# A change to a kernel

A Trainium2 kernel in raw Bass. Each change is traced through the code before it is run; then its result is given, and at the end why.

## The inputs

From the reference program:

~~~python
kernel_name = 'mk_metaformer_d1_conv_nchw256_r4_eb007f'
~~~

The reference program's inputs, by name, type and shape:

~~~text
x: float32 [2, 64, 16, 16]
L0_conv_w_qk: float32 [128, 64]
L0_conv_g_qk: float32 [128]
L0_conv_b_qk: float32 [128]
L0_conv_m_qk: float32 [128]
L0_conv_v_qk: float32 [128]
L0_conv_w_v: float32 [64, 64]
L0_conv_g_v: float32 [64]
L0_conv_b_v: float32 [64]
L0_conv_m_v: float32 [64]
L0_conv_v_v: float32 [64]
L0_conv_w_p: float32 [64, 64]
L0_conv_g_p: float32 [64]
L0_conv_b_p: float32 [64]
L0_conv_m_p: float32 [64]
L0_conv_v_p: float32 [64]
L0_ffn_Wr: float32 [64, 8]
L0_ffn_br: float32 [8]
L0_ffn_ln_g: float32 [8, 64]
L0_ffn_ln_b: float32 [8, 64]
L0_ffn_W1: float32 [8, 64, 256]
L0_ffn_b1: float32 [8, 256]
L0_ffn_W2: float32 [8, 256, 64]
L0_ffn_b2: float32 [8, 64]
~~~

## The kernel

This version passes the check below. Parts that the changes do not touch are left out, as marked.

~~~python
from contextlib import ExitStack
import numpy as np
import concourse.bass as bass
from concourse import mybir
F32 = mybir.dt.float32
F32R = mybir.dt.float32r
BF16 = mybir.dt.bfloat16
U32 = mybir.dt.uint32
ALU = mybir.AluOpType
ACT = mybir.ActivationFunctionType
AX = mybir.AxisListType
P = 128
B, C, N = 2, 64, 256
HEADS, HD = 8, 8
AREAS = 4
T = N // AREAS
HALVES = 2
NH = N // HALVES
AH = AREAS // HALVES
HP = HEADS // 2
HQ = HEADS // 2
Q = P // 4
E, HID = 8, 256
CH = E * HID // P
CE = HID // P
EP = E // 2
EPS_BN, EPS_C, EPS_T = 1e-5, 1e-6, 1e-5
CENTER = N
MEAN_B = CENTER + P
IDENT = 0
MEAN_D = IDENT + P
HMASK = MEAN_D + 1
IOTA = HMASK + HQ
QSCALE = IOTA + E
NCONST = QSCALE + 8
CENTER_D = 3
GAMMA, BETA, MEAN, VAR = 0, 4, 8, 12
LNG = 16
LNB = LNG + EP
B1 = LNB + EP
BR = B1 + CH
WR = BR + E
NPAR = WR + E
WARM = 6
def chunk(p, k, i):
    return (p + i * EP) * CE + k
def bias_col(p, k, i):
    return (p * CE + k) * 2 + i
def metaformer(nc, x_split, consts, params, wqkv, wproj, w1, w2, out):
    ctx = ExitStack()
    with ctx:
        def sb(name, shape, dt=F32):
            return ctx.enter_context(nc.sbuf_tensor(name, shape, dt))
        def sem(name):
            return ctx.enter_context(nc.semaphore(name))
        xs = sb("xs", [P, N + P + B])
        cst = sb("cst", [P, NCONST])
        par = sb("par", [P, NPAR])
        wq = sb("wq", [P, 4, P])
        wp = sb("wp", [C, P + C])
        wpr = sb("wpr", [C, P])
        wps = sb("wps", [P, 2, P])
        w1s = sb("w1s", [P, EP * HID])
        w2s = sb("w2s", [P, CH, C])
        warm = sb("warm", [P, P], BF16)
# ... lines 66 to 69 left out
        rstd = sb("rstd", [P, HALVES, B])
# ... lines 71 to 76 left out
        kmask = sb("kmask", [P, AREAS, HQ, T])
# ... lines 78 to 80 left out
        bnr = sb("bnr", [P, 4])
# ... lines 82 to 97 left out
        var2 = sb("var2", [P, HALVES, 2, B])
        rstd2 = sb("rstd2", [P, HALVES, 2, B])
        xn2 = sb("xn2", [P, HALVES, B * NH])
        lgs = sb("lgs", [P, HALVES, B, E])
        lg = sb("lg", [P, HALVES, B, E])
        top = sb("top", [P, HALVES, B, 8])
# ... lines 104 to 107 left out
        eq = sb("eq", [P, HALVES, 2, B, E])
        eqs = sb("eqs", [P, HALVES, 2, B, E])
        gate = sb("gate", [P, HALVES, 2, B, E])
        gsm = sb("gsm", [E, HALVES, B * NH])
        gates = sb("gates", [P, HALVES, EP, 2, B * NH])
        xe = sb("xe", [P, HALVES, EP, B * NH])
        hg = sb("hg", [P, HALVES * EP, CE, 2, B * NH])
        res = sb("res", [P, HALVES, NH])
        tiny = sb("tiny", [P, 1])
        two = [ctx.enter_context(nc.psum_tensor(f"two{i}", [P, 2, 512], F32)) for i in range(4)]
        bank = [two[i // 2][:, i % 2, :] for i in range(8)]
        XC = [bank[7], bank[6]]
        VARB = [bank[5], bank[4]]
        RB = [bank[3], bank[2]]
        QP = [bank[0], bank[4]]
        KP = [bank[1], bank[5]]
        VP = [bank[7], bank[6]]
        S = [two[0], two[1]]
        PT = [bank[0], bank[1]]
        OT = [bank[4], bank[5]]
        MISC = bank[7]
        XC2 = two[3]
        ROUT = [two[1], two[3]]
        AT = [0, 2 * P]
        RB2 = [bank[4][:, 0:B * NH].rearrange("p (b n) -> p b n", b=B), two[3][:, :, 0:NH]]
        GATE = [bank[4], bank[7]]
        H = [[bank[0], bank[1]], [bank[2], bank[3]]]
        FIN = [bank[4], bank[5]]
        ident = cst[:, IDENT:IDENT + P]
        (l_xs, l_cst, l_par, l_wq, l_wp, l_w1, l_w2) = (
            sem("l_" + n) for n in ("xs", "cst", "par", "wq", "wp", "w1", "w2"))
        stored = sem("stored")
        (p_xc, p_var, p_rb, p_q, p_k, p_v, p_pt, p_s, p_t, p_o, p_rz, p_wps, p_xc2, p_var2,
         p_rb2, p_lg, p_gate, p_h, p_fin) = (sem("p_" + n) for n in (
            "xc", "var", "rb", "q", "k", "v", "ptot", "s", "t", "o", "rz", "wps", "xc2",
            "var2", "rb2", "lg", "gate", "h", "fin"))
        (a_sq, a_ks, a_qs, a_kaff, a_q, a_v, a_wps, a_p, a_pt, a_rzs, a_sq2, a_th, a_g) = (sem("a_" + n) for n in (
            "sq", "ks", "qs", "kaff", "q", "v", "wps", "prob", "probT", "rzs", "sq2", "tanh", "gelu"))
        (v_xc, v_vare, v_xn, v_bn, v_kr, v_qr, v_kmask, v_ptot, v_max, v_sub, v_sum, v_rz, v_on, v_var2,
         v_xn2, v_lg, v_top, v_eq, v_eqs, v_gate, v_gsm, v_res) = (
            sem("v_" + n) for n in (
                "xc", "vare", "xn", "bn", "kr", "qr", "kmask", "ptot", "max", "sub", "sum", "rz", "on",
                "var2", "xn2", "lg", "top", "eq", "eqs", "gate", "gsm", "res"))
        (xc2_ready, wpr_ready, rzw_ready) = (sem(n) for n in ("xc2_ready", "wpr_ready", "rzw_ready"))
        xe_ready = [sem(f"xe_ready{n}") for n in range(HALVES * EP)]
        gate_landed = [sem(f"gate_landed{n}") for n in range(HALVES * EP)]
        gated = [[sem(f"gated{n}_{k}") for k in range(CE)] for n in range(HALVES * EP)]
        (g_warm, g_neg, g_zero, g_rstd, g_bnr, g_kmask, g_rstd2) = (
            sem("g_" + n) for n in (
                "warm", "neg", "zero", "rstd", "bnr", "kmask", "rstd2"))
        block = ctx.enter_context(nc.Block())
        @block.sync
        def _(sp):
            sp.dma_start(xs[:, :], x_split).then_inc(l_xs, 16)
            sp.dma_start(par[:, :], params).then_inc(l_par, 16)
            sp.dma_start(wq[:, :, :], wqkv).then_inc(l_wq, 16)
            sp.dma_start(cst[:, :], consts).then_inc(l_cst, 16)
            sp.dma_start(wp[:, :], wproj).then_inc(l_wp, 16)
            sp.dma_start(w1s[:, :], w1).then_inc(l_w1, 16)
            sp.dma_start(w2s[:, :, :], w2).then_inc(l_w2, 16)
            for f in range(HALVES):
                sp.wait_ge(v_gsm, f + 1)
                for p in range(EP):
                    for i in range(2):
                        e = p + i * EP
                        sp.dma_start(gates[:, f, p, i, :], gsm[e:e + 1, f, None, :].broadcast_to((1, P, B * NH)))\
                            .then_inc(gate_landed[f * EP + p], 16)
            for f in range(HALVES):
                sp.wait_ge(v_res, f + 1)
                sp.dma_start(out[:, f * NH:(f + 1) * NH], res[:, f, :]).then_inc(stored, 16)
            sp.wait_ge(stored, 16 * HALVES)
        @block.gpsimd
        def _(pool):
            def zeros():
                pool.memset(warm[:, :], 0.0).then_inc(g_warm, 1)
                pool.memset(neghalf[:, :], -0.5).then_inc(g_neg, 1)
                pool.memset(vblk[:, :, :, :, :], 0.0).then_inc(g_zero, 1)
            def bn_inverse():
                pool.wait_ge(g_neg, 1)
                pool.wait_ge(v_bn, 1)
                pool.tensor_tensor(bnr[:, :], bnv[:, :], neghalf[:, :], ALU.pow)\
                    .then_inc(g_bnr, 1)
            def norm1(f):
                pool.wait_ge(v_vare, f + 1)
                pool.tensor_tensor(rstd[:, f], vare[:, f], neghalf[:, 0:B], ALU.pow)\
                    .then_inc(g_rstd, 1)
            def norm2(f, i):
                pool.wait_ge(v_var2, 2 * f + i + 1)
                pool.tensor_tensor(rstd2[:, f, i], var2[:, f, i],
                                   neghalf[:, 0:B], ALU.pow).then_inc(g_rstd2, 1)
            def k_masked(a):
                pool.wait_ge(l_cst, 16)
                pool.wait_ge(a_kaff, 1)
                pool.tensor_tensor(
                    kmask[:, a], kaff[:, None, a - AH, :].broadcast_to((P, HQ, T)),
                    cst[:, HMASK:HMASK + HQ, None].broadcast_to((P, HQ, T)), ALU.mult)\
                    .then_inc(g_kmask, 1)
            def expert_input(f, p):
                pool.wait_ge(v_xn2, f + 1)
                pool.tensor_scalar(xe[:, f, p, :], xn2[:, f, :], par[:, LNG + p:LNG + p + 1],
                                   par[:, LNB + p:LNB + p + 1], ALU.mult, ALU.add)\
                    .then_inc(xe_ready[f * EP + p], 1)
            def hidden_gated(f, p, k):
                n = f * EP + p
                pool.wait_ge(gate_landed[n], 32)
                pool.wait_ge(a_g, 2 * CE * n + 2 * (k + 1))
                pool.tensor_tensor(hg[:, n, k], hg[:, n, k], gates[:, f, p], ALU.mult).then_inc(gated[n][k], 1)
            zeros()
            bn_inverse()
            norm1(0)
            norm1(1)
            k_masked(2)
            k_masked(3)
            norm2(0, 0)
            norm2(0, 1)
            expert_input(0, 1)
            expert_input(0, 3)
            expert_input(0, 2)
            norm2(1, 0)
            norm2(1, 1)
            hidden_gated(0, 0, 1)
            hidden_gated(0, 1, 0)
            hidden_gated(0, 3, 1)
            hidden_gated(1, 0, 0)
            hidden_gated(1, 0, 1)
            hidden_gated(1, 2, 1)
            hidden_gated(1, 3, 1)
            hidden_gated(1, 3, 0)
        @block.scalar
        def _(act):
            def exp_table():
                act.wait_ge(g_warm, 1)
                act.activation(tiny[:, :], warm[:, 0:1], ACT.Exp)
            def squares1(f):
# ... lines 242 to 245 left out
            def k_out(f):
                act.wait_ge(p_k, f + 1)
                act.wait_ge(v_bn, 5)
                act.activation(ks[:, f * NH:(f + 1) * NH], KP[f][:, 0:NH], ACT.Copy, scale=bnst[:, 1:2])\
                    .then_inc(a_ks, 1)
            def q_out(f):
                act.wait_ge(p_q, f + 1)
# ... lines 253 to 298 left out
            def squares2(f):
                act.wait_ge(p_xc2, f + 1)
                act.wait_ge(v_ptot, 2)
                act.activation(sq2[:, f], XC2[:, :, 0:NH],
                               ACT.Square, bias=cpt[:, 0:1]).then_inc(a_sq2, 1)
            def tanh(f):
                act.wait_ge(v_top, 5 * f + 5)
                act.activation(th[:, f, :], dif[:, f, :], ACT.Tanh, scale=0.5).then_inc(a_th, 1)
            def gelu(f, p):
                n = f * EP + p
                act.wait_ge(p_h, n + 1)
                for k in range(CE):
                    for i in range(2):
                        c = bias_col(p, k, i)
                        act.activation(hg[:, n, k, i, :], H[n % 2][i][:, k * B * NH:(k + 1) * B * NH],
                                       ACT.Gelu, bias=par[:, B1 + c:B1 + c + 1]).then_inc(a_g, 1)
            def centred2(f):
                act.wait_ge(p_xc2, f + 1)
                act.activation(xc2[:, f], XC2[:, :, 0:NH], ACT.Identity,
                               bias=cpt[:, 0:1]).then_inc(xc2_ready, 1)
            def gelu_table():
                act.activation(tiny[:, :], warm[:, 0:1], ACT.Gelu)
# ... lines 321 to 360 left out
        def _(dve):
# ... lines 362 to 405 left out
            def k_masked(a):
                dve.wait_ge(v_kr, a // AH + 1)
                dve.scalar_tensor_tensor(
                    out=kmask[:, a], in0=kr[:, None, a * T:(a + 1) * T].broadcast_to((P, HQ, T)),
                    scalar=bnst[:, 5:6], in1=cst[:, HMASK:HMASK + HQ, None].broadcast_to((P, HQ, T)),
                    op0=ALU.add, op1=ALU.mult).then_inc(v_kmask, 1)
# ... lines 412 to 439 left out
            def normalise(f):
                dve.wait_ge(p_o, AH * (f + 1))
                dve.wait_ge(a_rzs, f + 1)
                dve.tensor_tensor(on[:, f, :], OT[f][:, 0:NH], rzs[:, f, :], ALU.mult).then_inc(v_on, 1)
            def variance2(f):
                dve.wait_ge(p_var2, f + 1)
                dve.tensor_scalar(var2[:, f, 0, :, None], ROUT[f][:, :, AT[f]:AT[f] + 1], 1.0 + EPS_T, EPS_T * EPS_T,
                                  ALU.mult, ALU.add).then_inc(v_var2, 1)
                dve.tensor_scalar(var2[:, f, 1, :, None], ROUT[f][:, :, AT[f]:AT[f] + 1], EPS_T, None, ALU.add)\
                    .then_inc(v_var2, 1)
            def normed2(f):
                dve.wait_ge(p_rb2, f + 1)
                dve.wait_ge(xc2_ready, f + 1)
                dve.tensor_tensor(xn2[:, f, :].rearrange("p (b n) -> p b n", b=B), xc2[:, f],
                                  RB2[f], ALU.mult).then_inc(v_xn2, 1)
            def router1(f):
                dve.wait_ge(p_lg, f + 1)
                dve.wait_ge(g_rstd2, 2 * f + 2)
                dve.tensor_tensor(lgs[:, f], ROUT[f][:, :, AT[f] + 64:AT[f] + 64 + E],
                                  rstd2[:, f, 1, :, None].broadcast_to((P, B, E)), ALU.mult)\
                    .then_inc(v_lg, 1)
            def router2(f):
                dve.wait_ge(v_lg, 2 * f + 1)
                dve.tensor_tensor(lg[:, f], lgs[:, f], par[:, None, BR:BR + E].broadcast_to((P, B, E)),
                                  ALU.add).then_inc(v_lg, 1)
            def router3(f):
                dve.wait_ge(v_lg, 2 * f + 2)
                for b in range(B):
                    dve.max(top[:, f, b, :], lg[:, f, b, :]).then_inc(v_top, 1)
# ... lines 469 to 480 left out
            def gate_parts(f):
                dve.wait_ge(v_eq, 2 * f + 2)
                dve.tensor_tensor(eqs[:, f, 0], eq[:, f, 0], eq[:, f, 1], ALU.add).then_inc(v_eqs, 1)
                dve.tensor_tensor(eqs[:, f, 1], eq[:, f, 0], eq[:, f, 1], ALU.subtract).then_inc(v_eqs, 1)
            def gates_made(f):
                dve.wait_ge(a_th, f + 1)
                dve.wait_ge(v_eqs, 2 * f + 2)
                for b in range(B):
                    dve.scalar_tensor_tensor(out=gate[:, f, 0, b, :], in0=eqs[:, f, 1, b, :], scalar=th[:, f, b:b + 1],
                                             in1=eqs[:, f, 0, b, :], op0=ALU.mult, op1=ALU.add)\
                        .then_inc(v_gate, 1)
            def gates_turned(f):
                dve.wait_ge(p_gate, f + 1)
                dve.tensor_scalar(gsm[:, f, :], GATE[f][0:E, 2 * P:2 * P + B * NH], 0.5, None, ALU.mult).then_inc(v_gsm, 1)
            def expert_input(f, p):
                dve.wait_ge(v_xn2, f + 1)
                dve.tensor_scalar(xe[:, f, p, :], xn2[:, f, :], par[:, LNG + p:LNG + p + 1],
                                  par[:, LNB + p:LNB + p + 1], ALU.mult, ALU.add)\
                    .then_inc(xe_ready[f * EP + p], 1)
            def hidden_gated(f, p, k):
                n = f * EP + p
                dve.wait_ge(gate_landed[n], 32)
                dve.wait_ge(a_g, 2 * CE * n + 2 * (k + 1))
                dve.tensor_tensor(hg[:, n, k], hg[:, n, k], gates[:, f, p], ALU.mult).then_inc(gated[n][k], 1)
            def result(f):
                dve.wait_ge(p_fin, f + 1)
                dve.scalar_tensor_tensor(out=res[:, f, :], in0=FIN[f][:, 0:NH], scalar=ptot[:, 0:1],
                                         in1=xs[:, f * NH:(f + 1) * NH], op0=ALU.add, op1=ALU.add)\
                    .then_inc(v_res, 1)
            def projected_shift():
                dve.wait_ge(p_pt, 1)
# ... lines 512 to 546 left out
            prob_sum(3)
            prob_inverse(1)
            variance2(0)
            prob_spread(1)
            normed2(0)
            normalise(1)
            expert_input(0, 0)
            router1(0)
            router2(0)
            router3(0)
            router4(0)
            router5(0)
            gate_parts(0)
            variance2(1)
            gates_made(0)
            gates_turned(0)
            router1(1)
            router2(1)
            router3(1)
            router4(1)
            normed2(1)
            router5(1)
            expert_input(1, 1)
            expert_input(1, 0)
            gate_parts(1)
            expert_input(1, 2)
            gates_made(1)
            hidden_gated(0, 0, 0)
            expert_input(1, 3)
            hidden_gated(0, 1, 1)
            gates_turned(1)
            hidden_gated(0, 2, 1)
            hidden_gated(0, 2, 0)
            hidden_gated(0, 3, 0)
            hidden_gated(1, 1, 1)
            hidden_gated(1, 1, 0)
            hidden_gated(1, 2, 0)
            result(0)
            result(1)
        @block.tensor
        def _(pe):
            def fill(scratch):
                pe.matmul(scratch[:, :], warm[:, :], warm[:, 0:1].broadcast_to((P, 512)), start=True, stop=True)
            def warm_up():
                pe.wait_ge(g_warm, 1)
                for _ in range(WARM):
                    fill(bank[0])
            def fill_idle():
                pe.wait_ge(a_ks, 2)
                fill(bank[5])
            def centre1(f):
                pe.wait_ge(l_xs, 16)
                pe.matmul(XC[f][:, 0:NH], xs[:, CENTER:CENTER + P], xs[:, f * NH:(f + 1) * NH],
                          start=True, stop=True).then_inc(p_xc, 1)
            def var1_rows(f):
                pe.wait_ge(a_sq, f + 1)
                pe.matmul(VARB[f][:, 0:B], sq[:, f * NH:(f + 1) * NH], xs[:, MEAN_B:MEAN_B + B],
                          start=True, stop=True).then_inc(p_var, 1)
            def spread1(f):
                pe.wait_ge(l_cst, 16)
                pe.wait_ge(g_rstd, f + 1)
                for b in range(B):
                    mm = pe.matmul(RB[f][b * C:(b + 1) * C, 0:NH], rstd[:, f, b:b + 1].broadcast_to((P, C)),
# ... lines 610 to 632 left out
            def scores(a):
                pe.wait_ge(a_q, a // AH + 1)
                if a < 2:
                    pe.wait_ge(v_kmask, a + 1)
                    pe.wait_ge(a_ks, 1)
                else:
                    pe.wait_ge(g_kmask, a - 1)
                    pe.wait_ge(v_xn, 2)
                    pe.wait_ge(v_kr, 2)
                cols = slice((a % AH) * HQ * T, (a % AH + 1) * HQ * T)
                for g in range(2):
                    for b in range(B):
                        rows = slice(b * C + g * Q, b * C + (g + 1) * Q)
                        mm = pe.matmul(S[a // AH][b * C:(b + 1) * C, g, cols], qaff[rows, a * T:(a + 1) * T],
                                       kmask[rows, a].rearrange("p h j -> p (h j)"), start=True, stop=True)
                mm.then_inc(p_s, 1)
            def turn(a):
                pe.wait_ge(a_p, a + 1)
                if a < 2:
                    pe.wait_ge(v_sub, 2)
                else:
                    pe.wait_ge(a_pt, a - 1)
                for h in range(HP):
                    mm = pe.transpose(PT[a % 2][:, h * P:(h + 1) * P], prob[:, a % 2, h * P:(h + 1) * P], ident)
                mm.then_inc(p_t, 1)
            def attend(a):
                f, i = a // AH, a % AH
                pe.wait_ge(a_pt, a + 1)
                pe.wait_ge(a_v, 2 * AH * (f + 1))
                pe.wait_ge(a_ks, 2)
                if a == 0:
                    pe.wait_ge(a_qs, 2)
                for s in range(2):
                    for b in range(B):
                        for q in range(2):
                            rows = slice(b * C + q * Q, b * C + (q + 1) * Q)
                            mm = pe.matmul(OT[f][rows, i * T:(i + 1) * T], vblk[:, a, b, 2 * q + s, :],
                                           probT[:, a % 2, 2 * q + s, b * T:(b + 1) * T], start=(s == 0), stop=(s == 1))
                mm.then_inc(p_o, 1)
            def inverse_rows(f):
                pe.wait_ge(rzw_ready, f + 1)
                if f == 0:
                    pe.wait_ge(a_qs, 2)
                else:
                    pe.wait_ge(a_ks, 2)
                for i in range(AH):
                    for b in range(B):
                        rows = slice(b * C, (b + 1) * C)
                        mm = pe.matmul(OT[f][rows, 2 * P + i * T:2 * P + (i + 1) * T],
                                       rzw[rows, AH * f + i].rearrange("p h r -> p (h r)"), ident[rows, rows],
                                       start=True, stop=True)
                mm.then_inc(p_rz, 1)
            def scale_wp():
                pe.wait_ge(wpr_ready, 1)
                pe.wait_ge(l_cst, 16)
                pe.wait_ge(l_wq, 16)
                pe.wait_ge(a_v, 2 * AH)
                pe.matmul(MISC[:, 0:P], wpr[:, :], wq[0:C, CENTER_D, :], start=True, stop=True)
                pe.matmul(MISC[:, P:2 * P], wpr[:, :], ident[0:C, None, 0:C].broadcast_to((C, 2, C)),
                          start=True, stop=True).then_inc(p_wps, 1)
            def shift_of_v():
                pe.wait_ge(v_bn, 5)
                pe.wait_ge(a_wps, 1)
                pe.matmul(MISC[:, 384:385], wps[0:C, 1, :], bnst[0:C, 6:7], start=True, stop=True)
                pe.matmul(MISC[:, 386:387], wps[0:C, 0, :], bnst[0:C, 6:7], start=True, stop=False)
                pe.matmul(MISC[:, 386:387], wq[0:C, CENTER_D, :], bnst[0:C, 7:8], start=False, stop=True)\
                    .then_inc(p_pt, 1)
            def centre_residual(f):
                pe.wait_ge(v_ptot, 2)
                if f == 0:
                    pe.wait_ge(a_v, 2 * AH * HALVES)
                else:
                    pe.wait_ge(xc2_ready, 1)
                    pe.wait_ge(a_sq2, 1)
                for b in range(B):
                    rows = slice(b * C, (b + 1) * C)
                    pe.matmul(XC2[:, b, 0:NH], wq[rows, CENTER_D, :], xs[rows, f * NH:(f + 1) * NH],
                              start=True, stop=False)
            def centre_projected(f):
                pe.wait_ge(a_wps, 1)
                pe.wait_ge(v_on, f + 1)
                for b in range(B):
                    rows = slice(b * C, (b + 1) * C)
                    mm = pe.matmul(XC2[:, b, 0:NH], wps[rows, 0, :], on[rows, f, :], start=False, stop=True)
                mm.then_inc(p_xc2, 1)
            def var2_rows(f):
                pe.wait_ge(a_sq2, f + 1)
                if f == 0:
                    pe.wait_ge(v_sub, AREAS)
                else:
                    pe.wait_ge(xc2_ready, 2)
                for b in range(B):
                    rows = slice(b * C, (b + 1) * C)
                    mm = pe.matmul(ROUT[f][:, b, AT[f]:AT[f] + 1], sq2[rows, f, b, :], cst[rows, MEAN_D:MEAN_D + 1],
                                   start=True, stop=True)
                mm.then_inc(p_var2, 1)
            def spread2(f):
                pe.wait_ge(g_rstd2, 2 * f + 1)
                pe.wait_ge(xc2_ready, f + 1)
                if f == 1:
                    pe.wait_ge(v_lg, 3)
                for b in range(B):
                    mm = pe.transpose(RB2[f][:, b, :],
                                      rstd2[:, f, 0, b:b + 1].broadcast_to((P, P)), ident)
                mm.then_inc(p_rb2, 1)
            def logits(f):
                pe.wait_ge(xc2_ready, f + 1)
                pe.wait_ge(v_var2, 2 * f + 2)
                for b in range(B):
                    rows = slice(b * C, (b + 1) * C)
                    mm = pe.matmul(ROUT[f][:, b, AT[f] + 64:AT[f] + 64 + E], xc2[rows, f, b, :],
                                   par[rows, WR:WR + E], start=True, stop=True)
                mm.then_inc(p_lg, 1)
            def gate_rows(f):
                pe.wait_ge(v_gate, 2 * f + 2)
                pe.wait_ge(v_xn2, f + 1)
                for b in range(B):
                    mm = pe.transpose(GATE[f][0:E, 2 * P + b * NH:2 * P + (b + 1) * NH], gate[:, f, 0, b, :], ident)
                mm.then_inc(p_gate, 1)
            def hidden(f, p):
                n = f * EP + p
                pe.wait_ge(xe_ready[n], 1)
                if n == 0:
                    pe.wait_ge(l_w1, 16)
                    pe.wait_ge(a_pt, AREAS)
                if n >= 2:
                    pe.wait_ge(a_g, 2 * CE * (n - 1))
                if n == 1:
                    pe.wait_ge(v_lg, 1)
                for k in range(CE):
                    for i in range(2):
                        rows = slice(i * C, (i + 1) * C)
                        c = (p * CE + k) * P
                        mm = pe.matmul(H[n % 2][i][:, k * B * NH:(k + 1) * B * NH], w1s[rows, c:c + P],
                                       xe[rows, f, p, :], start=True, stop=True)
                mm.then_inc(p_h, 1)
            def expert_out(f, p):
                n = f * EP + p
                if n == 0:
                    pe.wait_ge(l_w2, 16)
                for k in range(CE):
                    pe.wait_ge(gated[n][k], 1)
                    for i in range(2):
                        for b in range(B):
                            mm = pe.matmul(FIN[f][b * C:(b + 1) * C, 0:NH], w2s[:, chunk(p, k, i), :],
                                           hg[:, n, k, i, b * NH:(b + 1) * NH], start=False,
                                           stop=(p == EP - 1 and k == CE - 1 and i == 1))
                if p == EP - 1:
                    mm.then_inc(p_fin, 1)
            def projected_rows(f):
                pe.wait_ge(v_on, f + 1)
                if f == 0:
                    pe.wait_ge(v_gsm, 1)
                for b in range(B):
                    rows = slice(b * C, (b + 1) * C)
                    pe.matmul(FIN[f][rows, 0:NH], wps[rows, 1, 0:C], on[rows, f, :], start=True, stop=False)
            def shift_rows(f):
                pe.wait_ge(v_gsm, f + 1)
                for b in range(B):
                    pe.matmul(FIN[f][b * C:(b + 1) * C, 0:NH], wp[0:E, P:P + C], gsm[:, f, b * NH:(b + 1) * NH],
                              start=False, stop=False)
            warm_up()
            centre1(0)
# ... lines 796 to 812 left out
            scores(2)
            scores(3)
            scale_wp()
            fill_idle()
            fill_idle()
            turn(0)
            fill_idle()
            fill_idle()
            turn(1)
            shift_of_v()
            attend(0)
            inverse_rows(0)
            attend(1)
            turn(2)
            centre_residual(0)
            centre_projected(0)
            fill_idle()
            turn(3)
            var2_rows(0)
            fill_idle()
            attend(2)
            attend(3)
            inverse_rows(1)
            spread2(0)
            logits(0)
            centre_residual(1)
            centre_projected(1)
            hidden(0, 0)
            projected_rows(1)
            var2_rows(1)
            hidden(0, 1)
            gate_rows(0)
            logits(1)
            hidden(0, 2)
            spread2(1)
            projected_rows(0)
            shift_rows(0)
            hidden(0, 3)
            hidden(1, 0)
            gate_rows(1)
            expert_out(0, 0)
            hidden(1, 1)
            expert_out(0, 1)
            hidden(1, 2)
            hidden(1, 3)
            shift_rows(1)
            expert_out(0, 2)
            expert_out(0, 3)
            expert_out(1, 0)
            expert_out(1, 1)
            expert_out(1, 2)
            expert_out(1, 3)
def shape_constants():
    row = np.arange(P)
    same = row[:, None] // C == row[None, :] // C
    first = np.zeros((P, P + B), np.float32)
    first[:, 0:P] = np.eye(P) - same / C
    first[:, P:P + B] = (row[:, None] // C == np.arange(B)) / C
    c = np.zeros((P, NCONST), np.float32)
    c[:, IDENT:IDENT + P] = np.eye(P)
    c[:, MEAN_D] = 1.0 / C
    c[:, HMASK:HMASK + HQ] = (row[:, None] % Q) // HD == np.arange(HQ)
    c[:, IOTA:IOTA + E] = np.arange(E)
    c[:, QSCALE:QSCALE + 8] = 1.0
    c[:, [QSCALE, QSCALE + 4]] = HD ** -0.5
    return first, c
def kernel(**inputs):
    import concourse.bacc as bacc
    from concourse.bass_utils import run_bass_kernel_spmd
    a = {k.replace("L0_", ""): np.asarray(v) for k, v in inputs.items()}
    x = a["x"].reshape(B, C, N)
    split = lambda v: np.tile(v, 2)
    par = np.zeros((P, NPAR), np.float32)
    for col, kind in ((GAMMA, "g"), (BETA, "b"), (MEAN, "m"), (VAR, "v")):
# ... lines 887 to 890 left out
        par[:, col + 3] = split(a[f"conv_{kind}_p"])
    pairs = lambda v: v.reshape(2, EP, *v.shape[1:])
    par[:, LNG:LNG + EP] = pairs(a["ffn_ln_g"]).transpose(0, 2, 1).reshape(P, EP)
    par[:, LNB:LNB + EP] = pairs(a["ffn_ln_b"]).transpose(0, 2, 1).reshape(P, EP)
    par[:, B1:B1 + CH] = pairs(a["ffn_b1"]).reshape(2, EP, CE, P).transpose(3, 1, 2, 0).reshape(P, CH)
    par[:, BR:BR + E] = a["ffn_br"]
    par[:, WR:WR + E] = np.tile(a["ffn_Wr"], (B, 1))
# ... lines 898 to 904 left out
    wqkv[:, :, CENTER_D, :] = np.tile(np.eye(C) - 1.0 / C, 2)
    wproj = np.zeros((C, P + C), np.float32)
    wproj[:, :P] = np.tile(a["conv_w_p"], B)
    wproj[:E, P:] = a["ffn_b2"]
    first, rest = shape_constants()
    arrays = {
        "x_split": np.concatenate([x.reshape(P, N), first], 1),
# ... lines 912 to 920 left out
    aps = [nc.dram_tensor(k, v.shape, F32, kind="ExternalInput").ap() for k, v in arrays.items()]
    out = nc.dram_tensor("out", (P, N), F32, kind="ExternalOutput").ap()
# ... lines 923 to 927 left out
~~~

## The check

Each version is built for the chip and then run in the instruction-level simulator with its race detector on. The run must end, and the outputs must be finite and agree with the reference within bounds. A version can fail by a data race, a semaphore race, a deadlock, NaN or inf, wrong values, a read of memory that it has not written, or a refusal by the build. The simulator fills memory that was never written with NaN and refuses most reads of bytes that still belong to an earlier tile.

## Change 1, to the kernel above

~~~diff
--- before.py
+++ after.py
@@ -32,12 +32,14 @@
 HMASK = MEAN_D + 1
 IOTA = HMASK + HQ
 QSCALE = IOTA + E
-NCONST = QSCALE + 8
+FOLD = QSCALE + 8
+NCONST = FOLD + C
 CENTER_D = 3
 GAMMA, BETA, MEAN, VAR = 0, 4, 8, 12
 LNG = 16
 LNB = LNG + EP
-B1 = LNB + EP
+B2 = LNB + E
+B1 = B2 + EP
 BR = B1 + CH
 WR = BR + E
 NPAR = WR + E
@@ -109,8 +111,13 @@
         eqs = sb("eqs", [P, HALVES, 2, B, E])
         gate = sb("gate", [P, HALVES, 2, B, E])
         gsm = sb("gsm", [E, HALVES, B * NH])
-        gates = sb("gates", [P, HALVES, EP, 2, B * NH])
-        xe = sb("xe", [P, HALVES, EP, B * NH])
+        gates0 = sb("gates0", [P, EP, B * NH])
+        gates1 = sb("gates1", [P, EP, 2, B * NH])
+        gate_rows_hbm = nc.dram_tensor("gate_rows_hbm", (HALVES, EP, 2, B * NH), F32, kind="Internal").ap()
+        w1g = sb("w1g", [P, EP * HID])
+        cb = sb("cb", [P, CH])
+        yg = sb("yg", [P, EP, B * NH])
+        acc = sb("acc", [P, EP - 1, B * NH])
         hg = sb("hg", [P, HALVES * EP, CE, 2, B * NH])
         res = sb("res", [P, HALVES, NH])
         tiny = sb("tiny", [P, 1])
@@ -130,31 +137,36 @@
         ROUT = [two[1], two[3]]
         AT = [0, 2 * P]
         RB2 = [bank[4][:, 0:B * NH].rearrange("p (b n) -> p b n", b=B), two[3][:, :, 0:NH]]
-        GATE = [bank[4], bank[7]]
+        GATE = [bank[5], bank[7]]
+        BIAS = bank[5][:, 0:CH]
         H = [[bank[0], bank[1]], [bank[2], bank[3]]]
-        FIN = [bank[4], bank[5]]
+        Y = [bank[4], bank[5]]
+        FIN = [bank[6], bank[7]]
         ident = cst[:, IDENT:IDENT + P]
         (l_xs, l_cst, l_par, l_wq, l_wp, l_w1, l_w2) = (
             sem("l_" + n) for n in ("xs", "cst", "par", "wq", "wp", "w1", "w2"))
         stored = sem("stored")
         (p_xc, p_var, p_rb, p_q, p_k, p_v, p_pt, p_s, p_t, p_o, p_rz, p_wps, p_xc2, p_var2,
-         p_rb2, p_lg, p_gate, p_h, p_fin) = (sem("p_" + n) for n in (
+         p_rb2, p_lg, p_gate, p_cb, p_h, p_y) = (sem("p_" + n) for n in (
             "xc", "var", "rb", "q", "k", "v", "ptot", "s", "t", "o", "rz", "wps", "xc2",
-            "var2", "rb2", "lg", "gate", "h", "fin"))
+            "var2", "rb2", "lg", "gate", "cb", "h", "y"))
         (a_sq, a_ks, a_qs, a_kaff, a_q, a_v, a_wps, a_p, a_pt, a_rzs, a_sq2, a_th, a_g) = (sem("a_" + n) for n in (
             "sq", "ks", "qs", "kaff", "q", "v", "wps", "prob", "probT", "rzs", "sq2", "tanh", "gelu"))
         (v_xc, v_vare, v_xn, v_bn, v_kr, v_qr, v_kmask, v_ptot, v_max, v_sub, v_sum, v_rz, v_on, v_var2,
-         v_xn2, v_lg, v_top, v_eq, v_eqs, v_gate, v_gsm, v_res) = (
+         v_xn2, v_lg, v_top, v_eq, v_eqs, v_gate, v_gsm, v_cb, v_yg, v_res) = (
             sem("v_" + n) for n in (
                 "xc", "vare", "xn", "bn", "kr", "qr", "kmask", "ptot", "max", "sub", "sum", "rz", "on",
-                "var2", "xn2", "lg", "top", "eq", "eqs", "gate", "gsm", "res"))
+                "var2", "xn2", "lg", "top", "eq", "eqs", "gate", "gsm", "cb", "yg", "res"))
+        p_fin = [sem(f"p_fin{f}") for f in range(HALVES)]
         (xc2_ready, wpr_ready, rzw_ready) = (sem(n) for n in ("xc2_ready", "wpr_ready", "rzw_ready"))
-        xe_ready = [sem(f"xe_ready{n}") for n in range(HALVES * EP)]
-        gate_landed = [sem(f"gate_landed{n}") for n in range(HALVES * EP)]
-        gated = [[sem(f"gated{n}_{k}") for k in range(CE)] for n in range(HALVES * EP)]
-        (g_warm, g_neg, g_zero, g_rstd, g_bnr, g_kmask, g_rstd2) = (
+        rows_written = [sem(f"rows_written{f}") for f in range(HALVES)]
+        gates0_landed = sem("gates0_landed")
+        gates1_landed = [sem(f"gates1_landed{j}") for j in range(2)]
+        gated = [[sem(f"gated{p}_{k}") for k in range(CE)] for p in range(EP)]
+        pairs_added = sem("pairs_added")
+        (g_warm, g_neg, g_zero, g_rstd, g_bnr, g_kmask, g_w1g, g_rstd2) = (
             sem("g_" + n) for n in (
-                "warm", "neg", "zero", "rstd", "bnr", "kmask", "rstd2"))
+                "warm", "neg", "zero", "rstd", "bnr", "kmask", "w1g", "rstd2"))
         block = ctx.enter_context(nc.Block())
         @block.sync
         def _(sp):
@@ -165,13 +177,19 @@
             sp.dma_start(wp[:, :], wproj).then_inc(l_wp, 16)
             sp.dma_start(w1s[:, :], w1).then_inc(l_w1, 16)
             sp.dma_start(w2s[:, :, :], w2).then_inc(l_w2, 16)
-            for f in range(HALVES):
-                sp.wait_ge(v_gsm, f + 1)
-                for p in range(EP):
-                    for i in range(2):
-                        e = p + i * EP
-                        sp.dma_start(gates[:, f, p, i, :], gsm[e:e + 1, f, None, :].broadcast_to((1, P, B * NH)))\
-                            .then_inc(gate_landed[f * EP + p], 16)
+            sp.wait_ge(v_gsm, 1)
+            sp.dma_start(gate_rows_hbm[0].rearrange("p i n -> (p i) n"), gsm[:, 0, :]).then_inc(rows_written[0], 16)
+            sp.wait_ge(rows_written[0], 16)
+            for i in range(2):
+                sp.dma_start(gates0[i * C:(i + 1) * C, :, :],
+                             gate_rows_hbm[0:1, :, i, :].broadcast_to((C, EP, B * NH))).then_inc(gates0_landed, 16)
+            sp.wait_ge(v_gsm, 2)
+            sp.dma_start(gate_rows_hbm[1].rearrange("p i n -> (p i) n"), gsm[:, 1, :]).then_inc(rows_written[1], 16)
+            sp.wait_ge(rows_written[1], 16)
+            for j in range(2):
+                sp.dma_start(gates1[:, 2 * j:2 * j + 2, :, :].rearrange("c p i n -> c (p i n)"),
+                             gate_rows_hbm[1:2, 2 * j:2 * j + 2, :, :].rearrange("f p i n -> f (p i n)")
+                             .broadcast_to((P, EP * B * NH))).then_inc(gates1_landed[j], 16)
             for f in range(HALVES):
                 sp.wait_ge(v_res, f + 1)
                 sp.dma_start(out[:, f * NH:(f + 1) * NH], res[:, f, :]).then_inc(stored, 16)
@@ -202,37 +220,38 @@
                     kmask[:, a], kaff[:, None, a - AH, :].broadcast_to((P, HQ, T)),
                     cst[:, HMASK:HMASK + HQ, None].broadcast_to((P, HQ, T)), ALU.mult)\
                     .then_inc(g_kmask, 1)
-            def expert_input(f, p):
-                pool.wait_ge(v_xn2, f + 1)
-                pool.tensor_scalar(xe[:, f, p, :], xn2[:, f, :], par[:, LNG + p:LNG + p + 1],
-                                   par[:, LNB + p:LNB + p + 1], ALU.mult, ALU.add)\
-                    .then_inc(xe_ready[f * EP + p], 1)
-            def hidden_gated(f, p, k):
-                n = f * EP + p
-                pool.wait_ge(gate_landed[n], 32)
-                pool.wait_ge(a_g, 2 * CE * n + 2 * (k + 1))
-                pool.tensor_tensor(hg[:, n, k], hg[:, n, k], gates[:, f, p], ALU.mult).then_inc(gated[n][k], 1)
+            def w1_scaled(p):
+                if p == 0:
+                    pool.wait_ge(l_par, 16)
+                    pool.wait_ge(l_w1, 16)
+                cols = slice(p * HID, (p + 1) * HID)
+                pool.tensor_scalar(w1g[:, cols], w1s[:, cols], par[:, LNG + p:LNG + p + 1], 1.0,
+                                   ALU.mult, ALU.mult).then_inc(g_w1g, 1)
+            def hidden_gated(p, k):
+                pool.wait_ge(gates1_landed[p // 2], 16)
+                pool.wait_ge(a_g, 2 * CE * (EP + p) + 2 * (k + 1))
+                pool.tensor_tensor(hg[:, EP + p, k], hg[:, EP + p, k], gates1[:, p], ALU.mult).then_inc(gated[p][k], 1)
+            def added(i):
+                pool.wait_ge(v_yg, i + 2)
+                if i > 0:
+                    pool.wait_ge(pairs_added, i)
+                pool.tensor_tensor(acc[:, i, :], acc[:, i - 1, :] if i else yg[:, 0, :], yg[:, i + 1, :],
+                                   ALU.add).then_inc(pairs_added, 1)
             zeros()
             bn_inverse()
             norm1(0)
             norm1(1)
             k_masked(2)
             k_masked(3)
+            w1_scaled(0)
+            w1_scaled(1)
+            w1_scaled(2)
+            w1_scaled(3)
             norm2(0, 0)
             norm2(0, 1)
-            expert_input(0, 1)
-            expert_input(0, 3)
-            expert_input(0, 2)
             norm2(1, 0)
             norm2(1, 1)
-            hidden_gated(0, 0, 1)
-            hidden_gated(0, 1, 0)
-            hidden_gated(0, 3, 1)
-            hidden_gated(1, 0, 0)
-            hidden_gated(1, 0, 1)
-            hidden_gated(1, 2, 1)
-            hidden_gated(1, 3, 1)
-            hidden_gated(1, 3, 0)
+            added(0)
         @block.scalar
         def _(act):
             def exp_table():
@@ -306,12 +325,14 @@
                 act.activation(th[:, f, :], dif[:, f, :], ACT.Tanh, scale=0.5).then_inc(a_th, 1)
             def gelu(f, p):
                 n = f * EP + p
+                if n == 0:
+                    act.wait_ge(v_cb, 1)
                 act.wait_ge(p_h, n + 1)
                 for k in range(CE):
                     for i in range(2):
                         c = bias_col(p, k, i)
                         act.activation(hg[:, n, k, i, :], H[n % 2][i][:, k * B * NH:(k + 1) * B * NH],
-                                       ACT.Gelu, bias=par[:, B1 + c:B1 + c + 1]).then_inc(a_g, 1)
+                                       ACT.Gelu, bias=cb[:, c:c + 1]).then_inc(a_g, 1)
             def centred2(f):
                 act.wait_ge(p_xc2, f + 1)
                 act.activation(xc2[:, f], XC2[:, :, 0:NH], ACT.Identity,
@@ -492,18 +513,26 @@
             def gates_turned(f):
                 dve.wait_ge(p_gate, f + 1)
                 dve.tensor_scalar(gsm[:, f, :], GATE[f][0:E, 2 * P:2 * P + B * NH], 0.5, None, ALU.mult).then_inc(v_gsm, 1)
-            def expert_input(f, p):
-                dve.wait_ge(v_xn2, f + 1)
-                dve.tensor_scalar(xe[:, f, p, :], xn2[:, f, :], par[:, LNG + p:LNG + p + 1],
-                                  par[:, LNB + p:LNB + p + 1], ALU.mult, ALU.add)\
-                    .then_inc(xe_ready[f * EP + p], 1)
-            def hidden_gated(f, p, k):
-                n = f * EP + p
-                dve.wait_ge(gate_landed[n], 32)
-                dve.wait_ge(a_g, 2 * CE * n + 2 * (k + 1))
-                dve.tensor_tensor(hg[:, n, k], hg[:, n, k], gates[:, f, p], ALU.mult).then_inc(gated[n][k], 1)
+            def hidden_gated(p, k):
+                dve.wait_ge(gates1_landed[p // 2], 16)
+                dve.wait_ge(a_g, 2 * CE * (EP + p) + 2 * (k + 1))
+                dve.tensor_tensor(hg[:, EP + p, k], hg[:, EP + p, k], gates1[:, p], ALU.mult).then_inc(gated[p][k], 1)
+            def added(i):
+                dve.wait_ge(v_yg, i + 2)
+                if i > 0:
+                    dve.wait_ge(pairs_added, i)
+                dve.tensor_tensor(acc[:, i, :], acc[:, i - 1, :] if i else yg[:, 0, :], yg[:, i + 1, :],
+                                  ALU.add).then_inc(pairs_added, 1)
+            def mix(p):
+                dve.wait_ge(p_y, p + 1)
+                dve.wait_ge(gates0_landed, 32)
+                dve.scalar_tensor_tensor(out=yg[:, p, :], in0=Y[p % 2][:, 0:B * NH], scalar=par[:, B2 + p:B2 + p + 1],
+                                         in1=gates0[:, p, :], op0=ALU.add, op1=ALU.mult).then_inc(v_yg, 1)
+            def bias_sum():
+                dve.wait_ge(p_cb, 1)
+                dve.tensor_tensor(cb[:, :], BIAS, par[:, B1:B1 + CH], ALU.add).then_inc(v_cb, 1)
             def result(f):
-                dve.wait_ge(p_fin, f + 1)
+                dve.wait_ge(p_fin[f], 1)
                 dve.scalar_tensor_tensor(out=res[:, f, :], in0=FIN[f][:, 0:NH], scalar=ptot[:, 0:1],
                                          in1=xs[:, f * NH:(f + 1) * NH], op0=ALU.add, op1=ALU.add)\
                     .then_inc(v_res, 1)
@@ -549,8 +578,8 @@
             variance2(0)
             prob_spread(1)
             normed2(0)
+            bias_sum()
             normalise(1)
-            expert_input(0, 0)
             router1(0)
             router2(0)
             router3(0)
@@ -566,21 +595,23 @@
             router4(1)
             normed2(1)
             router5(1)
-            expert_input(1, 1)
-            expert_input(1, 0)
             gate_parts(1)
-            expert_input(1, 2)
             gates_made(1)
-            hidden_gated(0, 0, 0)
-            expert_input(1, 3)
-            hidden_gated(0, 1, 1)
             gates_turned(1)
-            hidden_gated(0, 2, 1)
-            hidden_gated(0, 2, 0)
-            hidden_gated(0, 3, 0)
-            hidden_gated(1, 1, 1)
-            hidden_gated(1, 1, 0)
-            hidden_gated(1, 2, 0)
+            mix(0)
+            mix(1)
+            mix(2)
+            added(1)
+            mix(3)
+            added(2)
+            hidden_gated(0, 0)
+            hidden_gated(0, 1)
+            hidden_gated(1, 0)
+            hidden_gated(1, 1)
+            hidden_gated(2, 0)
+            hidden_gated(2, 1)
+            hidden_gated(3, 0)
+            hidden_gated(3, 1)
             result(0)
             result(1)
         @block.tensor
@@ -592,8 +623,19 @@
                 for _ in range(WARM):
                     fill(bank[0])
             def fill_idle():
-                pe.wait_ge(a_ks, 2)
-                fill(bank[5])
+                pe.wait_ge(a_qs, 2)
+                pe.wait_ge(v_vare, 2)
+                fill(bank[4])
+            def expert_bias(c):
+                if c == 0:
+                    pe.wait_ge(l_w1, 16)
+                    pe.wait_ge(l_par, 16)
+                    pe.wait_ge(a_ks, 2)
+                p = c // CE
+                mm = pe.matmul(BIAS[:, 2 * c:2 * c + 2], w1s[:, c * P:(c + 1) * P],
+                               par[:, LNB + 2 * p:LNB + 2 * p + 2], start=True, stop=True)
+                if c == EP * CE - 1:
+                    mm.then_inc(p_cb, 1)
             def centre1(f):
                 pe.wait_ge(l_xs, 16)
                 pe.matmul(XC[f][:, 0:NH], xs[:, CENTER:CENTER + P], xs[:, f * NH:(f + 1) * NH],
@@ -662,6 +704,8 @@
                 pe.wait_ge(a_ks, 2)
                 if a == 0:
                     pe.wait_ge(a_qs, 2)
+                if a == AH:
+                    pe.wait_ge(v_cb, 1)
                 for s in range(2):
                     for b in range(B):
                         for q in range(2):
@@ -674,7 +718,7 @@
                 if f == 0:
                     pe.wait_ge(a_qs, 2)
                 else:
-                    pe.wait_ge(a_ks, 2)
+                    pe.wait_ge(v_cb, 1)
                 for i in range(AH):
                     for b in range(B):
                         rows = slice(b * C, (b + 1) * C)
@@ -745,15 +789,19 @@
                 mm.then_inc(p_lg, 1)
             def gate_rows(f):
                 pe.wait_ge(v_gate, 2 * f + 2)
-                pe.wait_ge(v_xn2, f + 1)
+                if f == 0:
+                    pe.wait_ge(v_on, 2)
+                else:
+                    pe.wait_ge(v_xn2, 2)
                 for b in range(B):
                     mm = pe.transpose(GATE[f][0:E, 2 * P + b * NH:2 * P + (b + 1) * NH], gate[:, f, 0, b, :], ident)
                 mm.then_inc(p_gate, 1)
             def hidden(f, p):
                 n = f * EP + p
-                pe.wait_ge(xe_ready[n], 1)
+                if f == 0:
+                    pe.wait_ge(g_w1g, p + 1)
+                pe.wait_ge(v_xn2, f + 1)
                 if n == 0:
-                    pe.wait_ge(l_w1, 16)
                     pe.wait_ge(a_pt, AREAS)
                 if n >= 2:
                     pe.wait_ge(a_g, 2 * CE * (n - 1))
@@ -763,33 +811,52 @@
                     for i in range(2):
                         rows = slice(i * C, (i + 1) * C)
                         c = (p * CE + k) * P
-                        mm = pe.matmul(H[n % 2][i][:, k * B * NH:(k + 1) * B * NH], w1s[rows, c:c + P],
-                                       xe[rows, f, p, :], start=True, stop=True)
+                        mm = pe.matmul(H[n % 2][i][:, k * B * NH:(k + 1) * B * NH], w1g[rows, c:c + P],
+                                       xn2[rows, f, :], start=True, stop=True)
                 mm.then_inc(p_h, 1)
-            def expert_out(f, p):
-                n = f * EP + p
-                if n == 0:
+            def expert_out(p):
+                if p == 0:
                     pe.wait_ge(l_w2, 16)
+                    pe.wait_ge(v_xn2, 1)
+                elif p == 1:
+                    pe.wait_ge(v_gsm, 1)
+                else:
+                    pe.wait_ge(v_yg, p - 1)
                 for k in range(CE):
-                    pe.wait_ge(gated[n][k], 1)
+                    pe.wait_ge(a_g, 2 * CE * p + 2 * (k + 1))
+                    for i in range(2):
+                        mm = pe.matmul(Y[p % 2][i * C:(i + 1) * C, 0:B * NH], w2s[:, chunk(p, k, i), :],
+                                       hg[:, p, k, i, :], start=(k == 0), stop=(k == CE - 1))
+                mm.then_inc(p_y, 1)
+            def gated_out(p):
+                for k in range(CE):
+                    pe.wait_ge(gated[p][k], 1)
                     for i in range(2):
                         for b in range(B):
-                            mm = pe.matmul(FIN[f][b * C:(b + 1) * C, 0:NH], w2s[:, chunk(p, k, i), :],
-                                           hg[:, n, k, i, b * NH:(b + 1) * NH], start=False,
+                            mm = pe.matmul(FIN[1][b * C:(b + 1) * C, 0:NH], w2s[:, chunk(p, k, i), :],
+                                           hg[:, EP + p, k, i, b * NH:(b + 1) * NH], start=False,
                                            stop=(p == EP - 1 and k == CE - 1 and i == 1))
                 if p == EP - 1:
-                    mm.then_inc(p_fin, 1)
+                    mm.then_inc(p_fin[1], 1)
+            def sum_rows():
+                pe.wait_ge(pairs_added, EP - 1)
+                for b in range(B):
+                    mm = pe.matmul(FIN[0][b * C:(b + 1) * C, 0:NH], cst[:, FOLD:FOLD + C],
+                                   acc[:, EP - 2, b * NH:(b + 1) * NH], start=False, stop=True)
+                mm.then_inc(p_fin[0], 1)
             def projected_rows(f):
                 pe.wait_ge(v_on, f + 1)
-                if f == 0:
-                    pe.wait_ge(v_gsm, 1)
+                pe.wait_ge(v_xn2, 2)
+                pe.wait_ge(v_lg, 3)
+                if f == 1:
+                    pe.wait_ge(v_gsm, 2)
                 for b in range(B):
                     rows = slice(b * C, (b + 1) * C)
                     pe.matmul(FIN[f][rows, 0:NH], wps[rows, 1, 0:C], on[rows, f, :], start=True, stop=False)
-            def shift_rows(f):
-                pe.wait_ge(v_gsm, f + 1)
-                for b in range(B):
-                    pe.matmul(FIN[f][b * C:(b + 1) * C, 0:NH], wp[0:E, P:P + C], gsm[:, f, b * NH:(b + 1) * NH],
+            def shift_rows():
+                pe.wait_ge(v_gsm, 2)
+                for b in range(B):
+                    pe.matmul(FIN[1][b * C:(b + 1) * C, 0:NH], wp[0:E, P:P + C], gsm[:, 1, b * NH:(b + 1) * NH],
                               start=False, stop=False)
             warm_up()
             centre1(0)
@@ -813,23 +880,31 @@
             scores(2)
             scores(3)
             scale_wp()
+            turn(0)
+            turn(1)
+            shift_of_v()
             fill_idle()
             fill_idle()
-            turn(0)
             fill_idle()
             fill_idle()
-            turn(1)
-            shift_of_v()
+            fill_idle()
+            fill_idle()
             attend(0)
             inverse_rows(0)
             attend(1)
             turn(2)
             centre_residual(0)
             centre_projected(0)
-            fill_idle()
             turn(3)
             var2_rows(0)
-            fill_idle()
+            expert_bias(0)
+            expert_bias(1)
+            expert_bias(2)
+            expert_bias(3)
+            expert_bias(4)
+            expert_bias(5)
+            expert_bias(6)
+            expert_bias(7)
             attend(2)
             attend(3)
             inverse_rows(1)
@@ -837,31 +912,31 @@
             logits(0)
             centre_residual(1)
             centre_projected(1)
+            var2_rows(1)
+            logits(1)
+            spread2(1)
             hidden(0, 0)
+            gate_rows(0)
+            hidden(0, 1)
+            gate_rows(1)
+            projected_rows(0)
             projected_rows(1)
-            var2_rows(1)
-            hidden(0, 1)
-            gate_rows(0)
-            logits(1)
+            shift_rows()
+            expert_out(0)
             hidden(0, 2)
-            spread2(1)
-            projected_rows(0)
-            shift_rows(0)
+            expert_out(1)
             hidden(0, 3)
+            expert_out(2)
             hidden(1, 0)
-            gate_rows(1)
-            expert_out(0, 0)
+            expert_out(3)
             hidden(1, 1)
-            expert_out(0, 1)
+            sum_rows()
             hidden(1, 2)
+            gated_out(0)
             hidden(1, 3)
-            shift_rows(1)
-            expert_out(0, 2)
-            expert_out(0, 3)
-            expert_out(1, 0)
-            expert_out(1, 1)
-            expert_out(1, 2)
-            expert_out(1, 3)
+            gated_out(1)
+            gated_out(2)
+            gated_out(3)
 def shape_constants():
     row = np.arange(P)
     same = row[:, None] // C == row[None, :] // C
@@ -872,9 +947,10 @@
     c[:, IDENT:IDENT + P] = np.eye(P)
     c[:, MEAN_D] = 1.0 / C
     c[:, HMASK:HMASK + HQ] = (row[:, None] % Q) // HD == np.arange(HQ)
-    c[:, IOTA:IOTA + E] = np.arange(E)
+    c[:, IOTA:IOTA + E] = np.arange(E).reshape(2, EP).T.reshape(E)
     c[:, QSCALE:QSCALE + 8] = 1.0
     c[:, [QSCALE, QSCALE + 4]] = HD ** -0.5
+    c[:, FOLD:FOLD + C] = row[:, None] % C == np.arange(C)
     return first, c
 def kernel(**inputs):
     import concourse.bacc as bacc
@@ -891,7 +967,9 @@
         par[:, col + 3] = split(a[f"conv_{kind}_p"])
     pairs = lambda v: v.reshape(2, EP, *v.shape[1:])
     par[:, LNG:LNG + EP] = pairs(a["ffn_ln_g"]).transpose(0, 2, 1).reshape(P, EP)
-    par[:, LNB:LNB + EP] = pairs(a["ffn_ln_b"]).transpose(0, 2, 1).reshape(P, EP)
+    for i in range(2):
+        par[i * C:(i + 1) * C, LNB + i:LNB + E:2] = pairs(a["ffn_ln_b"])[i].T
+    par[:, B2:B2 + EP] = pairs(a["ffn_b2"]).transpose(0, 2, 1).reshape(P, EP)
     par[:, B1:B1 + CH] = pairs(a["ffn_b1"]).reshape(2, EP, CE, P).transpose(3, 1, 2, 0).reshape(P, CH)
     par[:, BR:BR + E] = a["ffn_br"]
     par[:, WR:WR + E] = np.tile(a["ffn_Wr"], (B, 1))
@@ -905,7 +983,7 @@
     wqkv[:, :, CENTER_D, :] = np.tile(np.eye(C) - 1.0 / C, 2)
     wproj = np.zeros((C, P + C), np.float32)
     wproj[:, :P] = np.tile(a["conv_w_p"], B)
-    wproj[:E, P:] = a["ffn_b2"]
+    wproj[:E, P:] = pairs(a["ffn_b2"]).transpose(1, 0, 2).reshape(E, C)
     first, rest = shape_constants()
     arrays = {
         "x_split": np.concatenate([x.reshape(P, N), first], 1),
~~~

### Trace

1. The diff in order:
 - Constants: FOLD adds 64 `cst` columns. LNB widens to 8, B2 takes 4, so B1=32, BR=48, WR=56, NPAR=64.
 - Buffers: `gates`/`xe` become `gates0`, `gates1`, a DRAM `gate_rows_hbm`, `w1g`, `cb`, `yg`, `acc`.
 - PSUM: GATE moves to banks 5/7, BIAS is bank 5 columns 0:16, Y is banks 4/5, FIN is banks 6/7.
 - Semaphores: `p_cb`, `p_y`, `v_cb`, `v_yg`, `p_fin[f]`, `rows_written`, `gates0_landed`, `gates1_landed`, `gated[p][k]`, `pairs_added`, `g_w1g`.
 - Sync: gate rows go out to DRAM and come back broadcast.
 - GpSimd: expert inputs and gatings go; four `w1_scaled` and `added(0)` come.
 - ScalarE: `gelu` takes its bias from `cb`, with a wait on `v_cb`.
 - VectorE: `bias_sum`, `mix`, `added` and a new call order.
 - TensorE: `fill_idle` on bank 4, `expert_bias`, new waits in `attend` and `inverse_rows`, `expert_out`/`gated_out`/`sum_rows`, a new call order.
 - Host: IOTA permuted, FOLD filled, `ln_b` and `b2` repacked.

2. Host layouts. IOTA becomes `arange(8).reshape(2,4).T` = 0,4,1,5,2,6,3,7, so gate column 2p+i is expert p+4i. `wproj[:E, P:]` is repacked by `transpose(1, 0, 2)`, so row 2p+i is also expert p+4i. `gate_rows_hbm[0]` as `(p i) n` has the same order. The use of IOTA lies in router4/router5, partly left out; nothing is guessed there. `par[i*C:(i+1)*C, LNB+i:LNB+E:2]` has shape 64x4, matching `pairs(...)[i].T`; the other half stays zero from `np.zeros`. For c=5, p=2, the matmul takes columns LNB+4 and LNB+5 and writes BIAS 10 and 11, equal to `bias_col(2,1,0)` and `bias_col(2,1,1)`. The values agree.

3. Gate DMAs. Does a broadcast read DRAM before the rows land? `sp.wait_ge(rows_written[0], 16)` stands between the write and the read, and the Trainium skill's DMA page states that the full count of 16 means all data landed. `gates0_landed` collects two DMAs and its only wait is for 32, the full total. In `gates1`, each j covers 2·2·256 = 1024 = EP·B·NH elements with its own semaphore. These close.

4. Operands of new instructions. `w1_scaled` is SBUF to SBUF on GpSimd, after `l_par` and `l_w1`. `added` touches only `yg` and `acc`. `mix` has one PSUM tensor input, Y, and `gates0` from SBUF; the PSUM page allows VectorE one PSUM tensor input. `bias_sum` has BIAS from PSUM and `par` from SBUF. No GpSimd instruction touches PSUM.

5. Expert bias on bank 5. The writer is `expert_bias(0..7)`, gated at c=0 by `l_w1`, `l_par` and `a_ks >= 2`. The last one, c=7, does `mm.then_inc(p_cb, 1)`. The reader is `dve.wait_ge(p_cb, 1)` and then `tensor_tensor(cb, BIAS, ...)` with `.then_inc(v_cb, 1)`. Could `attend(2)`, which writes OT[1] = bank 5, collide with that read? The new `if a == AH: pe.wait_ge(v_cb, 1)` with AH=2 holds `attend(2)` until the read is done, and `inverse_rows(1)` has the same wait. The collision closes, but the wait puts a VectorE instruction ahead of `attend(2)`.

6. Is `bias_sum` reachable at that time? The new VectorE order is `variance2(0)`, `prob_spread(1)`, `normed2(0)`, `bias_sum()`, `normalise(1)`. So `v_cb` can rise from 0 only after `normed2(0)` has passed its waits. `normed2(0)` begins with `dve.wait_ge(p_rb2, f + 1)`, that is `p_rb2 >= 1`.

7. Who increments `p_rb2`? Only `spread2(f)`, by `mm.then_inc(p_rb2, 1)`. The calls are `spread2(0)` and `spread2(1)`. The TensorE order is `var2_rows(0)`, `expert_bias(0)` to `expert_bias(7)`, `attend(2)`, `attend(3)`, `inverse_rows(1)`, `spread2(0)`, `logits(0)`. Neither hunk around those calls moves `spread2(0)`: it lies after `inverse_rows(1)` in the earlier list, and the next hunk starts at or after it. `spread2(1)` is later still.

8. The cycle in numbers. TensorE finishes `expert_bias(7)` and `p_cb` = 1. It then stops in `attend(2)` at `v_cb >= 1`, with `v_cb` = 0. VectorE passes `variance2(0)` (p_var2 = 1 from `var2_rows(0)`), at best also `prob_spread(1)`, and stops in `normed2(0)` at `p_rb2 >= 1`, with `p_rb2` = 0. `bias_sum`, the only incrementer of `v_cb`, stands behind it on the same queue. `spread2(0)` stands behind `attend(2)`.

9. Can anything break the cycle? `v_cb` has one increment in the whole kernel, in `bias_sum`. GpSimd's `norm2(0, 0)` may raise `g_rstd2`, but that only readies `spread2(0)`, which has not been reached. A wait blocks its engine's own stream, and the queue page gives VectorE as strict FIFO; TensorE's reordering covers only LDWEIGHTS pulled ahead of in-flight matmuls, not a matmul past a semaphore wait in program order. Was the cycle there before? The old `attend(2)` waited only on `a_pt`, `a_v` and `a_ks`, none of them behind `normed2(0)` as printed, so the edge is new. Nothing opens it, on any schedule.

10. Remaining places, briefly. ScalarE's `gelu(0, 0)` also waits for `v_cb`, so it hangs as well. `expert_out(0)` writes bank 4 after `v_xn2 >= 1`, the last RB2[0] read. `expert_out(1)` writes bank 5 after `v_gsm >= 1`, the GATE[0] read. `expert_out(2)` waits `v_yg >= 1` and `expert_out(3)` waits `v_yg >= 2`, matching Y[0] and Y[1]. `projected_rows(1)` waits `v_gsm >= 2`, so the GATE[1] transposes, which clear bank 7 bits in quadrant 0, precede its `start=True`. The ScalarE call list is left out, so the place of `tanh(1)` against the gelus is not judged.

11. Weighing. The layouts, the DMA handshakes and the later bank reuse close on printed lines. The cycle `attend(2)` → `v_cb` → `bias_sum` behind `normed2(0)` → `p_rb2` → `spread2(0)` behind `attend(2)` is certain on every schedule and is met before the new expert code of the second part. The forecast is that the run should stop with TensorE and VectorE waiting on each other.

Verdict before the run: it deadlocks (chance of passing: 3 in 100).

### Result

The version deadlocked.

~~~text
DeadlockException: Deadlock detected!
simulate(): machine quiescent with 40 timeline(s) still parked — deadlock:
  core 0 I-103: parked on SemWait { wait: SyncWait { sync_type: semaphore, id: 154, ant_name: Some("v_var2"), wait_mode: sem_ge_imm, wait_value: Some(3), wait_reg: None }, receive_overhead_ns: 35 }
  core 0 I-183: parked on SemWait { wait: SyncWait { sync_type: semaphore, id: 118, ant_name: Some("p_rz"), wait_mode: sem_ge_imm, wait_value: Some(2), wait_reg: None }, receive_overhead_ns: 4 }
  core 0 I-324: parked on SemWait { wait: SyncWait { sync_type: semaphore, id: 122, ant_name: Some("p_rb2"), wait_mode: sem_ge_imm, wait_value: Some(1), wait_reg: None }, receive_overhead_ns: 11 }
  core 0 I-60: parked on SemWait { wait: SyncWait { sync_type: semaphore, id: 161, ant_name: Some("v_gsm"), wait_mode: sem_ge_imm, wait_value: Some(1), wait_reg: None }, receive_overhead_ns: 0 }
  core 0 I-623: parked on SemWait { wait: SyncWait { sync_type: semaphore, id: 162, ant_name: Some("v_cb"), wait_mode: sem_ge_imm, wait_value: Some(1), wait_reg: None }, receive_overhead_ns: 29 }
[cut]
~~~

## Trying a fix

Step 8's cycle is the cut message's `v_cb` >= 1 (I-623) and `p_rb2` >= 1 (I-324); `bias_sum` must precede `normed2(0)`. The same slip recurs: `spread2(1)` needs `v_lg` 3 from `router1(1)`, behind `gates_turned(0)`, whose `p_gate` comes from `gate_rows(0)`, behind `spread2(1)`.

~~~diff
--- before.py
+++ after.py
@@ -578,6 +578,6 @@
             variance2(0)
             prob_spread(1)
+            bias_sum()
             normed2(0)
-            bias_sum()
             normalise(1)
             router1(0)
@@ -588,7 +588,7 @@
             gate_parts(0)
             variance2(1)
+            router1(1)
             gates_made(0)
             gates_turned(0)
-            router1(1)
             router2(1)
             router3(1)
~~~

`bias_sum` now needs only `p_cb`, raised before `attend(2)`. `router1(1)` needs `p_lg` 2 and `g_rstd2` 4; both follow from `variance2(1)` and `logits(1)`, ahead of `spread2(1)`. No count changes. The main risk is the unprinted ScalarE order: `gate_rows(1)` now precedes `hidden(0, 2)`, so a `tanh(1)` placed behind `gelu(0, 2)` would stop the run again. A pass is somewhat more likely than not. Chance of passing: 62 in 100.

The patched version deadlocked.

~~~text
DeadlockException: Deadlock detected!
simulate(): machine quiescent with 18 timeline(s) still parked — deadlock:
  core 0 I-107: parked on SemWait { wait: SyncWait { sync_type: semaphore, id: 163, ant_name: Some("v_yg"), wait_mode: sem_ge_imm, wait_value: Some(2), wait_reg: None }, receive_overhead_ns: 35 }
  core 0 I-205: parked on SemWait { wait: SyncWait { sync_type: semaphore, id: 126, ant_name: Some("p_h"), wait_mode: sem_ge_imm, wait_value: Some(3), wait_reg: None }, receive_overhead_ns: 8 }
  core 0 I-206: parked on DeviceAcquire { device: Engine { engine: Activation, component: WAIT_STAGE }, role: OTHER, parts: DeviceParts { mask: 65535, mode: 0 } }
  core 0 I-207: parked on DeviceAcquire { device: Engine { engine: Activation, component: WAIT_STAGE }, role: OTHER, parts: DeviceParts { mask: 65535, mode: 0 } }
[cut]
~~~

### A second try, on top of the first

The first two cycles are gone, and one that they hid now shows. I-205 waits for `p_h` >= 3, the wait of `gelu(0, 2)`, so ScalarE has passed `gelu(0, 1)`. I-107 waits for `v_yg` >= 2, GpSimd's `added(0)`. The message is cut before TensorE. Between `hidden(0, 1)` and `hidden(0, 2)`, `gate_rows(1)` needs `v_gate` 4 from `gates_made(1)`, which needs `a_th` 2. So `tanh(1)` likely stands behind `gelu(0, 2)` in the unprinted ScalarE list. The change set this off by lifting `gate_rows(1)` from behind `hidden(1, 0)`. A repair must restore that order; `projected_rows(1)` and `shift_rows` follow, needing `v_gsm` 2. `hidden(1, 0)` must also precede `expert_out(2)`, whose `v_yg` 1 comes from `mix(0)`, behind `gates_made(1)`.

~~~diff
--- before.py
+++ after.py
@@ -919,14 +919,14 @@
             gate_rows(0)
             hidden(0, 1)
-            gate_rows(1)
             projected_rows(0)
-            projected_rows(1)
-            shift_rows()
             expert_out(0)
             hidden(0, 2)
             expert_out(1)
             hidden(0, 3)
+            hidden(1, 0)
+            gate_rows(1)
+            projected_rows(1)
+            shift_rows()
             expert_out(2)
-            hidden(1, 0)
             expert_out(3)
             hidden(1, 1)
~~~

The earlier kernel passed with `gate_rows(1)` after `hidden(1, 0)`, so `tanh(1)` can be reached there wherever it stands. `hidden(1, 0)` needs only `a_g` 12 and `v_xn2` 2. `expert_out(2)` then finds `mix(0)` reachable, and bank 7 still takes the gate transposes before `projected_rows(1)`. What remains is a race or wrong value in the second half, which no run has reached. The printed waits close, so a pass is likely. Chance of passing: 80 in 100.

The patched version passed the check.

The run ends clean; the patched version was not run on a chip. The patch cures the cycles by call order alone; it gives up the early `gate_rows(1)`. No hunk was tested alone. The place of `tanh(1)` remains a guess at left-out lines, so "must also precede" is not shown: `hidden(1, 0)` may follow `expert_out(2)` if `tanh(1)` precedes `gelu(1, 0)`. "A repair must restore that order" is too strong: by the printed waits, calling `tanh(1)` before `gelu(0, 2)` would also open this cycle; that was not run.

## Why change 1 failed

The deciding rule comes from the code: each stream passes its waits in program order, so a wait whose needed increment lies behind a wait of the same circle is never met. Before the change, `attend(2)` had no wait on VectorE's `bias_sum()`.

The second cycle, not shown by a run of its own, follows the same rule. Before the change, `gate_rows(0)` stood ahead of `spread2(1)` on TensorE, which kept `gates_turned(0)` free to let `router1(1)` through.

The second run stopped with ScalarE at `gelu(0, 2)`, which points to a further cycle. A matrix product that feeds a `gelu` must not stand behind work that needs a `tanh` called after that `gelu`. The earlier place of `gate_rows(1)`, behind `hidden(1, 0)`, protected this. That `tanh(1)` stands behind `gelu(0, 2)` is an inference, since the call list is left out.

By the code a chip would hang too, since the Trainium skill's "Debugging Trainium Hangs" page names unsatisfiable semaphore waits as a cause.

The trace in hindsight. The forecast was right, for the right cause; steps 5 to 8 decided it. The first message settles step 8's "at best also `prob_spread(1)`": VectorE passed it. GpSimd parked at `v_var2` >= 3 shows that both first-half `norm2` waits were passed.

Step 10 is right that `gelu(0, 0)` waits for `v_cb` and cannot run, but that is probably not where ScalarE stops: of the parked instructions printed only I-623 names `v_cb`, and ScalarE is likely I-183, held at `p_rz` >= 2. This stays an inference.

The trace did not find the second cycle, through `gates_turned(0)` and `spread2(1)`. Step 10 left open the place of `tanh(1)` against the gelus, and the second run's stop fits that place. Step 11 weighed the layouts, the DMA handshakes and the bank reuse, but not the order of the moved calls. The patched version, which mends all three, passed.

To carry over. When a change adds a wait on one engine for a new instruction on another, list every wait ahead of that instruction on its queue and check that none needs work behind the new wait. After finding one cycle, repeat this for the other reordered calls, here `gates_turned(0)` against `spread2(1)` and `gate_rows(1)` against `hidden(0, 2)`. Where a call list is left out, the order that passed before is the only one shown to work with it, and any new waits still have to be checked against it.
